# A change to a kernel

A Trainium2 kernel in raw Bass. Each change is traced through the code before it is run; then its result is given, and at the end why.

## The inputs

From the reference program:

~~~python
kernel_name = 'mk_seq_preln_d1_jaxref_r2_b5c8cb'
~~~

The reference program's inputs, by name, type and shape:

~~~text
L0_attn_x: float32 [4, 2048, 512]
L0_attn_conv_w: float32 [512, 1, 4]
L0_attn_conv_b: float32 [512]
L0_attn_Win: float32 [512, 80]
L0_attn_b_in: float32 [80]
L0_attn_Wout: float32 [16, 512]
L0_attn_b_out: float32 [512]
L0_attn_A_log: float32 [16]
L0_ffn_w_router: float32 [512, 64]
L0_ffn_b_router: float32 [64]
L0_ffn_we_gate: float32 [64, 512, 256]
L0_ffn_we_up: float32 [64, 512, 256]
L0_ffn_we_down: float32 [64, 256, 512]
L0_ffn_ws_gate: float32 [512, 256]
L0_ffn_ws_up: float32 [512, 256]
L0_ffn_ws_down: float32 [256, 512]
~~~

## The kernel

This version passes the check below. Parts that the changes do not touch are left out, as marked.

~~~python
from contextlib import ExitStack
import concourse.bass as bass
from concourse import mybir
ALU = mybir.AluOpType
ACT = mybir.ActivationFunctionType
AX = mybir.AxisListType
F32 = mybir.dt.float32
F32R = mybir.dt.float32r
BF16 = mybir.dt.bfloat16
I32 = mybir.dt.int32
U32 = mybir.dt.uint32
P = 128
B, L, D = 4, 2048, 512
T = B * L
# ... lines 15 to 17 left out
E, F, TOPK = 64, 256, 8
FC = F // P
GROUPS, TOP_GROUPS = 8, 4
GSIZE = E // GROUPS
# ... lines 22 to 24 left out
ROW = D + E
# ... lines 26 to 28 left out
TILES = T * TOPK // P + E
SUB = 4
WSLOTS = 4
UNROLL = 8
# ... lines 33 to 35 left out
def after(eng, sem, count):
    if not isinstance(count, int) or count > 0:
        eng.wait_ge(sem, count)
def peeled(eng, n, body):
    body(0)
    with eng.Fori(1, n - 1) as i:
        body(i)
    body(n - 1)
def constants(nc, k):
    with ExitStack() as ctx:
        fill = ctx.enter_context(nc.sbuf_tensor("fill", [P, SLOTS // P], I32))
# ... lines 47 to 54 left out
        def _(pool):
            nc.gpsimd.memset(k.ident[:], 0.0).then_inc(cleared, 1)
            nc.gpsimd.memset(k.tri[:], 1.0).then_inc(cleared, 1)
            nc.gpsimd.memset(k.ones[:], 1.0)
# ... lines 59 to 62 left out
            nc.gpsimd.iota(k.slot_base_i[:], [[REGION, E]], base=SLOT0, channel_multiplier=0).then_inc(made, 1)
            nc.gpsimd.iota(k.token_i[:], [[L, SUB]], base=0, channel_multiplier=1).then_inc(made, 1)
            nc.gpsimd.iota(k.tile_i[:], [[P, TILES // P + 1]], base=0, channel_multiplier=1).then_inc(made, 1)
# ... lines 66 to 92 left out
def ssm_inputs(nc, k):
# ... lines 94 to 96 left out
    with ExitStack() as ctx:
        def sb(name, shape, dt=F32):
            return ctx.enter_context(nc.sbuf_tensor(name, shape, dt))
        def ps(name, shape, dt=F32):
            return ctx.enter_context(nc.psum_tensor(name, shape, dt))
        def sem(name):
            return ctx.enter_context(nc.semaphore("a_" + name))
# ... lines 104 to 122 left out
        w_loaded = sem("w_loaded")
# ... lines 124 to 143 left out
        def _(sp):
            sp.dma_start(win[:], k.Win.rearrange("(c p) n -> p c n", p=P)).then_inc(w_loaded, 16)
            sp.dma_start(taps[:], k.conv_w.rearrange("(c p) o t -> p c (o t)", p=P)).then_inc(w_loaded, 16)
            with nc.allow_non_contiguous_dma(reason="512 biases"):
                sp.dma_start(conv_b[:], k.conv_b.rearrange("(c p) -> p c", p=P)).then_inc(w_loaded, 16)
            for j in range(2):
                sp.dma_start(b_pair[0:N_STATE, j:j + 1], k.b_in[0:N_STATE].unsqueeze(1)).then_inc(w_loaded, 16)
            sp.dma_start(b_pair[N_STATE:PROJ, :], k.b_in[N_STATE:5 * N_STATE].rearrange("(n j) -> n j", j=2)) \
                .then_inc(w_loaded, 16)
# ... lines 153 to 167 left out
        def _(v):
            v.sem_inc(normed, SUB)
# ... lines 170 to 174 left out
            v.wait_ge(w_loaded, 16 * 6)
# ... lines 176 to 192 left out
            with v.Fori(0, B * QT) as n:
# ... lines 194 to 202 left out
                for s in range(SUB):
                    v.wait_ge(turned_done, SUB * n + s + 1)
                    nc.vector.tensor_scalar(xn[:, s, :], x_in[:, s, :], moments[:, s, 0:1], rstd[:, s:s + 1],
                                            ALU.subtract, ALU.mult).then_inc(normed, 1)
        @block.tensor
        def _(pe):
            pe.sem_inc(turned_done, SUB)
            pe.sem_inc(product_done, QT)
# ... lines 211 to 239 left out
        def _(act):
            act.sem_inc(xnT_ready, SUB)
            act.sem_inc(proj_ready, 2)
# ... lines 243 to 252 left out
            def keep_product(b, q):
                act.wait_ge(product_done, QT * b + q + 1 + QT)
                if q == 0:
                    after(act, proj_stored, 32 * b)
                nc.scalar.activation(proj[:, QL * q:QL * (q + 1)], product[q % 2][:], ACT.Identity,
                                     bias=bias[:]).then_inc(proj_ready, 1)
            def batch(b):
# ... lines 260 to 265 left out
                nc.scalar.copy(proj[0:PROJ, L - 1:L], b48[:]).then_inc(last_set, 1)
# ... lines 267 to 270 left out
def scan_states(nc, k):
    R = B * N_STATE
    with ExitStack() as ctx:
        def sb(name, shape, dt=F32):
            return ctx.enter_context(nc.sbuf_tensor("s_" + name, shape, dt))
        def sem(name):
            return ctx.enter_context(nc.semaphore("s_" + name))
        part = sb("part", [R, 3, 2, L])
# ... lines 279 to 302 left out
        delta, bm, cm = (part[:, j, 0, :] for j in range(3))
        @block.sync
        def _(sp):
            for b in range(B):
                sp.dma_start(a_log[N_STATE * b:N_STATE * (b + 1), :], k.A_log.unsqueeze(1)).then_inc(loaded, 16)
            for half in range(2):
                for b in range(B):
                    sp.dma_start(part[N_STATE * b:N_STATE * (b + 1), 0, half, :],
                                 k.proj[b, half, 0:N_STATE, :]).then_inc(loaded, 16)
            for j in (1, 2):
                for half in range(2):
                    for b in range(B):
                        sp.dma_start(part[N_STATE * b:N_STATE * (b + 1), j, half, :],
                                     k.proj[b, half, N_STATE * j:N_STATE * (j + 1), :]).then_inc(loaded_bc, 16)
        @block.gpsimd
        def _(pool):
# ... lines 319 to 322 left out
            for x in (1, 2):
                nc.gpsimd.tensor_tensor(part[:, x, 0, :], part[:, x, 0, :], part[:, x, 1, :],
# ... lines 325 to 339 left out
        def _(v):
            v.wait_ge(loaded, 16 * 3 * B)
            nc.vector.tensor_tensor(delta, delta, part[:, 0, 1, :], ALU.add).then_inc(delta_ready, 1)
            v.wait_ge(exp_ready, 1)
            nc.vector.tensor_scalar(is_big[:], e_a[:], A_EPS, None, ALU.is_ge)
            nc.vector.tensor_scalar(is_small[:], e_a[:], A_EPS, None, ALU.is_lt)
# ... lines 346 to 361 left out
            nc.vector.scalar_tensor_tensor(out=t0[:], in0=delta, scalar=0.0, in1=t4[:], op0=ALU.max,
                                           op1=ALU.subtract).then_inc(softplus_ready, 1)
# ... lines 364 to 388 left out
def token_tiles(nc, k):
    G = L // P
    R = B * N_STATE + 1
    with ExitStack() as ctx:
        def sb(name, shape, dt=F32):
            return ctx.enter_context(nc.sbuf_tensor("t_" + name, shape, dt))
        def ps(name, shape, dt=F32):
            return ctx.enter_context(nc.psum_tensor("t_" + name, shape, dt))
        def sem(name):
            return ctx.enter_context(nc.semaphore("t_" + name))
        w_gu = sb("w_gu", [P, 2, DC, F])
        w_down = sb("w_down", [P, FC, D])
        w_r = sb("w_r", [P, DC, 2, E])
# ... lines 402 to 416 left out
        scores = sb("scores", [P, 2, SUB, E])
        biased = sb("biased", [P, SUB, E])
# ... lines 419 to 434 left out
        masked = sb("masked", [P, SUB, E])
        top = sb("top", [P, SUB, TOPK])
        struck = sb("struck", [P, SUB, E])
        chosen = sb("chosen", [P, SUB, E], BF16)
        picked = sb("picked", [P, SUB, E])
        total = sb("total", [P, SUB])
        weights = sb("weights", [P, SUB, E])
        slot = sb("slot", [P, SUB, E])
        key = sb("key", [P, SUB, E])
# ... lines 444 to 448 left out
        ps_r = ps("ps_r", [P, SUB, 2 * E])
# ... lines 450 to 452 left out
        ps_rank = ps("ps_rank", [P, SUB + 1, E])
        w_loaded = sem("w_loaded")
        x_loaded = [sem(f"x_loaded{i}") for i in range(SUB)]
        chs_ready = sem("chs_ready")
        y_done = sem("y_done")
# ... lines 458 to 467 left out
        gu_done = sem("gu_done")
# ... lines 469 to 486 left out
        def walk(eng, step):
# ... lines 488 to 496 left out
            with eng.Fori(2, G // 2 - 1) as n:
# ... lines 498 to 500 left out
        def _(sp):
            for j, w in enumerate((k.ws_gate, k.ws_up)):
                sp.dma_start(w_gu[:, j, :, :], w.rearrange("(p c) f -> p c f", c=DC)).then_inc(w_loaded, 16)
            sp.dma_start(w_down[:], k.ws_down.rearrange("(p c) d -> p c d", c=FC)).then_inc(w_loaded, 16)
            for j in range(2):
                sp.dma_start(w_r[:, :, j, :], k.w_router.rearrange("(p c) e -> p c e", c=DC)).then_inc(w_loaded, 16)
# ... lines 507 to 546 left out
        def _(pool):
            def deviation(g):
                pool.wait_ge(var_ready, g + 1)
                after(pool, normed, SUB * g)
                nc.gpsimd.tensor_tensor(rstd[:], var_eps[:], k.nhalf[:], ALU.pow).then_inc(rstd_ready, 1)
            def scatter(g, half, tiles):
                pool.wait_ge(idx_ready, g + 1)
                pool.sem_inc(scatter_begun, 1)
                for s in tiles:
                    for j in range(TOPK):
                        pool.indirect_dma_start(k.slots, bass.IndirectOffsetOnAxis(slot_idx[:, half, s, j:j + 1], 0),
# ... lines 558 to 572 left out
        def _(pe):
            pe.sem_inc(xt_done, 2 * SUB)
            pe.sem_inc(gu_done, 2)
            pe.sem_inc(ht_done, 2)
            pe.sem_inc(o_done, 2)
            def ssm_out(g, half, s):
# ... lines 579 to 581 left out
                nc.tensor.matmul(ps_y[:], chs[:, half, :], k.wout[:, s, :], start=True, stop=True).then_inc(y_done, 1)
# ... lines 583 to 590 left out
            def gate_up(g, s):
# ... lines 592 to 597 left out
                last.then_inc(gu_done, 1)
# ... lines 599 to 622 left out
            def rank(g):
                pe.wait_ge(chosen_ready, g + 1)
                pe.wait_ge(rank_read, g + 1)
                for s in range(SUB + 1):
                    for t in range(min(s + 1, SUB)):
                        last = nc.tensor.matmul(ps_rank[:, s, :], (k.tri if t == s else k.ones)[:], chosen[:, t, :],
# ... lines 629 to 652 left out
            pe.wait_ge(w_loaded, 16 * 5)
# ... lines 654 to 661 left out
        def _(act):
            act.sem_inc(xT_ready, 1)
            act.sem_inc(scored, SUB)
            act.sem_inc(hT_ready, 1)
            def copy_states(g, half):
                after(act, y_done, SUB * (g - 1))
                nc.scalar.copy(chs[:, half, :], k.states[:, bass.ds(P * g, P)]).then_inc(chs_ready, 1)
            def normalize(g, half, s):
                if s == 0:
                    act.wait_ge(shift_ready, g + 1)
                    after(act, xn_stored[half], 8 * SUB * (g - half))
# ... lines 673 to 675 left out
            def keep_x(g, s):
                i = SUB * g + s
                act.wait_ge(xt_done, i + 1 + 2 * SUB)
                act.wait_ge(gu_done, i + 1)
                nc.scalar.copy(xT[:, s % 2], ps_x[:]).then_inc(xT_ready, 1)
            def sigmoid(g, s):
                i = SUB * g + s
                act.wait_ge(gu_done, i + 3)
                act.wait_ge(h_made, i + 1)
                nc.scalar.activation(sig[:, s % 2, :], ps_gu[s % 2][:, 0, :], ACT.Sigmoid).then_inc(sig_ready, 1)
            def score(g, half, s):
                i = SUB * g + s
                act.wait_ge(r_done, i + 1)
                if s == 0:
                    after(act, weights_ready, g - 1)
                nc.scalar.activation(scores[:, half, s, :], ps_r[:, s, 0:E], ACT.Sigmoid).then_inc(scored, 1)
            def keep_h(g, s):
# ... lines 693 to 695 left out
                nc.scalar.copy(hT[:, s % 2], ps_h[:]).then_inc(hT_ready, 1)
# ... lines 697 to 724 left out
        def _(v):
            v.sem_inc(x1_made, SUB)
            v.sem_inc(h_made, 2)
            v.sem_inc(out_made, 1)
            v.sem_inc(rank_read, 1)
            nc.vector.memset(ones8[:], 1.0)
            def residual(g, half, s):
                v.wait_ge(y_done, SUB * g + s + 1)
                v.wait_ge(x_loaded[s], 16 * g + 16)
                nc.vector.tensor_tensor(x1[:, half, s, :], x_in[:, s, :], ps_y[:], ALU.add).then_inc(x1_made, 1)
            def spread(g, half, tiles):
                v.drain()
                for s in tiles:
# ... lines 738 to 756 left out
            def finish(g, half, s):
                i = SUB * g + s
                v.wait_ge(o_done, i + 3)
                after(v, out_stored[s], 16 * g)
                nc.vector.tensor_tensor(y_out[:, s, :], x1[:, half, s, :], ps_o[:], ALU.add).then_inc(out_made, 1)
            def group_scores(g, half):
                v.wait_ge(scored, SUB * (g + 1) + SUB)
                nc.vector.tensor_tensor(biased[:], scores[:, half], k.router_bias[:].unsqueeze(1).to_broadcast(
                    [P, SUB, E]), ALU.add)
# ... lines 766 to 818 left out
            def weigh(g, half):
# ... lines 820 to 826 left out
                nc.vector.reciprocal(total[:], total[:])
                v.drain()
                after(v, weights_stored, 16 * SUB * g)
                nc.vector.scalar_tensor_tensor(out=weights[:], in0=picked[:], scalar=ROUTED_SCALE,
                                               in1=total[:].unsqueeze(2).to_broadcast([P, SUB, E]),
                                               op0=ALU.mult, op1=ALU.mult).then_inc(weights_ready, 1)
            def place(g, half):
                v.wait_ge(rank_done, g + 1)
                nc.vector.tensor_tensor(slot[:], ps_rank[:, 0:SUB, :],
                                        k.slot_next[:].unsqueeze(1).to_broadcast([P, SUB, E]), ALU.add)
                v.drain()
                nc.vector.tensor_tensor(key[:], slot[:], chosen[:], ALU.mult)
                nc.vector.tensor_tensor(k.slot_next[:], k.slot_next[:], ps_rank[:, SUB, :],
                                        ALU.add).then_inc(rank_read, 1)
                v.drain()
                for s in range(SUB):
                    nc.vector.max(key8[:, s, :], key[:, s, :])
                v.drain()
                after(v, scattered[half], 8 * SUB * TOPK * (g - half))
                nc.vector.tensor_copy(slot_idx[:, half], key8[:])
                nc.vector.tensor_copy(token_idx[:, half], k.token_f[:])
                v.drain()
                nc.vector.tensor_scalar(k.token_f[:], k.token_f[:], float(P), None, ALU.add).then_inc(idx_ready, 1)
            def step(g, half, s, behind, ahead):
                if s < 2 and ahead >= 1:
                    for t in (2 * s, 2 * s + 1):
                        residual(g + 1, 1 - half, t)
                    spread(g + 1, 1 - half, (2 * s, 2 * s + 1))
                if s == 1 and ahead >= 1:
                    variance()
                if s == 2 and ahead >= 1:
                    shifts(g + 1)
                if s == 0 and behind >= 2:
                    place(g - 2, half)
                hidden(g, s)
                if behind >= 1:
                    if s == 0:
                        group_scores(g - 1, 1 - half)
                    elif s == 1:
                        open_groups()
                    elif s == 2:
                        choose(g - 1)
                    else:
                        weigh(g - 1, 1 - half)
                if s > 0:
                    finish(g, half, s - 1)
                elif behind >= 1:
                    finish(g - 1, 1 - half, SUB - 1)
            for s in range(SUB):
                residual(0, 0, s)
            spread(0, 0, range(SUB))
            variance()
            shifts(0)
            walk(v, step)
            finish(G - 1, 1, SUB - 1)
            place(G - 2, 0)
            group_scores(G - 1, 1)
            open_groups()
            choose(G - 1)
            weigh(G - 1, 1)
            place(G - 1, 1)
def tile_table(nc, k):
    Q = TILES // P + 1
    with ExitStack() as ctx:
        def sb(name, shape, dt=F32):
            return ctx.enter_context(nc.sbuf_tensor("q_" + name, shape, dt))
        count = sb("count", [P, E])
        ones = sb("ones", [P, E])
        begun_i = sb("begun_i", [P, E], I32)
        tiles = sb("tiles", [P, E])
        used = sb("used", [P, E])
        upto = sb("upto", [P, E])
        last = sb("last", [P, 1])
        this = sb("this", [P, Q])
        before = sb("before", [P, Q])
        expert = sb("expert", [P, Q])
        order = sb("order", [P, Q])
        order_before = sb("order_before", [P, Q])
        first = sb("first", [P, Q])
        order_i = sb("order_i", [P, Q], I32)
# ... lines 907 to 916 stand in the diff
        ps_ids = [ctx.enter_context(nc.psum_tensor(f"q_ps_ids{q}", [P, P], F32)) for q in range(Q)]
        made = ctx.enter_context(nc.semaphore("q_made"))
        stored = ctx.enter_context(nc.semaphore("q_stored"))
        rows_ready = ctx.enter_context(nc.semaphore("q_rows_ready"))
        lists_loaded = [ctx.enter_context(nc.semaphore(f"q_lists_loaded{q}")) for q in range(Q)]
        lists_ready = ctx.enter_context(nc.semaphore("q_lists_ready"))
        ids_turned = ctx.enter_context(nc.semaphore("q_ids_turned"))
        block = ctx.enter_context(nc.Block())
        @block.vector
        def _(v):
            nc.vector.memset(ones[:], 1.0)
            nc.vector.tensor_tensor(count[:], k.slot_next[:], k.slot_base[:], ALU.subtract)
            v.drain()
            nc.vector.tensor_scalar(begun_i[:], count[:], float(P - 1), None, ALU.add)
            v.drain()
            nc.vector.tensor_scalar(begun_i[:], begun_i[:], P.bit_length() - 1, None, ALU.logical_shift_right)
            v.drain()
            nc.vector.tensor_copy(tiles[:], begun_i[:])
            v.drain()
# ... lines 936 to 941 stand in the diff
            nc.vector.tensor_scalar(this[:], k.tile_f[:], last[:], None, ALU.min)
            nc.vector.tensor_scalar(before[:], before[:], last[:], None, ALU.min)
            nc.vector.tensor_scalar(alive[:], k.tile_f[:], last[:], None, ALU.is_le)
            v.drain()
            for q in range(Q):
                for j, (tile, what, of) in enumerate(((this, expert, ones), (this, order, used),
# ... lines 948 to 954 stand in the diff
            nc.vector.scalar_tensor_tensor(out=start[:], in0=start[:], scalar=float(P), in1=before[:], op0=ALU.mult,
                                           op1=ALU.add)
            v.drain()
            nc.vector.tensor_tensor(start[:], start[:], alive[:], ALU.mult)
            nc.vector.tensor_copy(order_i[:], order[:])
            nc.vector.tensor_tensor(order_before[:], order_before[:], order[:], ALU.not_equal)
            nc.vector.tensor_scalar(before[:], k.tile_f[:], 0.0, None, ALU.is_equal)
            v.drain()
            nc.vector.tensor_scalar(list_row[:], start[:], 1.0 / P, float((E * REGION + SLOT0) // P), ALU.mult,
                                    ALU.add).then_inc(rows_ready, 1)
            nc.vector.tensor_tensor(first[:], first[:], k.tile_f[:], ALU.subtract)
            nc.vector.tensor_scalar(place_i[:], order_i[:], WSLOTS - 1, None, ALU.bitwise_and)
            nc.vector.tensor_tensor(new[:], order_before[:], before[:], ALU.max)
            v.drain()
            nc.vector.tensor_tensor(first[:], first[:], alive[:], ALU.mult)
            nc.vector.tensor_copy(place[:], place_i[:])
            nc.vector.scalar_tensor_tensor(out=new[:], in0=expert[:], scalar=2.0, in1=new[:], op0=ALU.mult, op1=ALU.add)
            v.drain()
# ... lines 973 to 978 stand in the diff
                v.wait_ge(lists_loaded[q], 16)
                nc.vector.tensor_copy(lists_f[:, q, :], lists[:, q, :]).then_inc(lists_ready, 1)
            for q in range(Q):
                v.wait_ge(ids_turned, q + 1)
                nc.vector.tensor_copy(k.tile_ids[:, q, :], ps_ids[q][:])
        @block.gpsimd
        def _(pool):
            pool.wait_ge(rows_ready, 1)
            for q in range(Q):
                pool.indirect_dma_start(lists[:, q, :], None, k.slots.rearrange("(r c) o -> r (c o)", c=P),
                                        bass.IndirectOffsetOnAxis(list_row[:, q:q + 1], 0)) \
                    .then_inc(lists_loaded[q], 16)
        @block.tensor
        def _(pe):
            for q in range(Q):
                pe.wait_ge(lists_ready, q + 1)
                nc.tensor.transpose(ps_ids[q][:], lists_f[:, q, :], k.ident[:]).then_inc(ids_turned, 1)
        @block.sync
        def _(sp):
            sp.wait_ge(made, 1)
            sp.dma_start(k.table.rearrange("(q p) f -> p q f", p=P), table[:]).then_inc(stored, 16)
            sp.wait_ge(stored, 16)
            sp.dma_start(k.tiles[:], k.table.rearrange("t f -> (t f)").unsqueeze(0)).then_inc(stored, 16)
            sp.wait_ge(stored, 32)
# ... lines 1003 to 1009 stand in the diff
            return ctx.enter_context(nc.sbuf_tensor("e_" + name, shape, dt))
        def ps(name, shape, dt=F32):
            return ctx.enter_context(nc.psum_tensor("e_" + name, shape, dt))
        def sem(name):
            return ctx.enter_context(nc.semaphore("e_" + name))
        W = 2 * DC * F + FC * D
        DOWN = 2 * DC * F
        w_raw = sb("w_raw", [P, 2, W])
        w_high = sb("w_high", [P, WSLOTS, W], F32R)
        w_low = sb("w_low", [P, WSLOTS, W], F32R)
        x_ids = sb("x_ids", [P, UNROLL], U32)
        y_ids = sb("y_ids", [P, UNROLL], U32)
        x = sb("x", [P, XS, ROW])
        weight = sb("weight", [P, XS])
        xT_high = sb("xT_high", [P, 2, DC, P], F32R)
        xT_low = sb("xT_low", [P, 2, DC, P], F32R)
        silu = sb("silu", [P, 2, F])
        h = sb("h", [P, 2, F])
        hT_high = sb("hT_high", [P, 2, FC, P], F32R)
        hT_low = sb("hT_low", [P, 2, FC, P], F32R)
        y = sb("y", [P, YS, D])
        ps_x = [ps(f"ps_x{i}", [P, DC, P]) for i in range(2)]
# ... lines 1032 to 1038 stand in the diff
        retired = sem("retired")
        pool_begun = sem("pool_begun")
        sp_begun = sem("sp_begun")
        act_begun = sem("act_begun")
        dve_begun = sem("dve_begun")
# ... lines 1044 to 1050 stand in the diff
        gu_done = sem("gu_done")
        silu_ready = sem("silu_ready")
        h_made = sem("h_made")
        ht_done = sem("ht_done")
        hT_high_ready = sem("hT_high_ready")
        hT_low_ready = sem("hT_low_ready")
        y_done = sem("y_done")
        y_made = sem("y_made")
        block = ctx.enter_context(nc.Block())
        def walk(eng, step):
            for s in range(UNROLL):
                step(s, s)
            with eng.Fori(1, TILES // UNROLL - 1) as n:
                for s in range(UNROLL):
                    step(UNROLL * n + s, s)
            for s in range(UNROLL):
                step(TILES - UNROLL + s, s)
# ... lines 1068 to 1074 stand in the diff
                self.eng, self.held = eng, [None] * UNROLL
            def load(self, i, s):
                if exists(i):
                    word = entry(self.eng, i, 0, 2 * WSLOTS * E - 1)
                    self.held[s % UNROLL] = [self.eng.snap(word & (WSLOTS - 1)), word]
            def place(self, s):
                return self.held[s][0]
            def is_new(self, s):
                return (self.held[s][1] & WSLOTS) > 0
            def expert(self, s):
                return self.held[s][1] // (2 * WSLOTS)
        def split_weights(eng, words, s, move):
            half = eng.snap(words.place(s) & 1)
            with eng.If(words.is_new(s)):
                move(half, words.place(s))
        @block.sync
        def _(sp):
            words = Words(sp)
            def load_weights(i, s):
# ... lines 1094 to 1105 stand in the diff
            def step(i, s):
                if exists(i - RETIRE):
                    retire(i - RETIRE, (s - RETIRE) % UNROLL)
                if exists(i + AHEAD_W):
                    load_weights(i + AHEAD_W, (s + AHEAD_W) % UNROLL)
            sp.sem_inc(retired, 1)
            for i in range(AHEAD_W):
                load_weights(i, i)
            walk(sp, step)
            for i in range(RETIRE, 0, -1):
                retire(TILES - i, UNROLL - i)
        @block.gpsimd
        def _(pool):
            def gather(i, s):
                pool.wait_ge(ids_ready, i + 1)
                after(pool, xt_done, i - XS + 1)
                after(pool, weight_ready, i - XS + 1)
                pool.sem_inc(pool_begun, 1)
                pool.indirect_dma_start(x[:, s % XS, :], None, k.rows, bass.IndirectOffsetOnAxis(x_ids[:, s:s + 1], 0)) \
                    .then_inc(gathered[s % XS], 16)
            def add(i, s):
                first = entry(pool, i, 1, TILES)
                pool.wait_ge(y_made, i + 1)
                pool.wait_ge(retired, first)
                pool.sem_inc(pool_begun, 1)
                pool.indirect_dma_start(k.out, bass.IndirectOffsetOnAxis(y_ids[:, s:s + 1], 0), y[:, s % YS, :], None,
                                        compute_op=ALU.add).then_inc(added[s % YS], 16)
            def step(i, s):
                if exists(i + AHEAD_X):
                    gather(i + AHEAD_X, (s + AHEAD_X) % UNROLL)
                if exists(i - 2):
                    add(i - 2, (s - 2) % UNROLL)
            for i in range(AHEAD_X):
                gather(i, i)
            walk(pool, step)
            for i in (2, 1):
                add(TILES - i, UNROLL - i)
            for j in range(YS):
                pool.wait_ge(added[j], 16 * TILES // YS)
        @block.tensor
        def _(pe):
            words = Words(pe)
            def turn_x(i, s):
                pe.wait_ge(gathered[s % XS], 16 // XS * (i - s % XS) + 16)
                after(pe, xT_low_ready, i - 1)
                chunks = x[:, s % XS, 0:D].rearrange("p (q c) -> p c q", c=DC)
                for c in range(DC):
                    last = nc.tensor.transpose(ps_x[s % 2][:, c, :], chunks[:, c, :], k.ident[:])
                last.then_inc(xt_done, 1)
            def gate_up(i, s):
# ... lines 1156 to 1162 stand in the diff
                for x, w in ((xT_high, high), (xT_high, low), (xT_low, high)):
                    if x is xT_low:
                        pe.wait_ge(xT_low_ready, i + 1)
                    for c in range(DC):
                        last = nc.tensor.matmul(ps_gu[s % 2][:], x[:, s % 2, c, :], w[:, c], start=(n == 0),
                                                stop=(n == 3 * DC - 1))
                        n += 1
                last.then_inc(gu_done, 1)
            def down(i, s):
# ... lines 1172 to 1177 stand in the diff
                for x, w in ((hT_high, high), (hT_high, low), (hT_low, high)):
                    if x is hT_low:
                        pe.wait_ge(hT_low_ready, i + 1)
                    for c in range(FC):
                        last = nc.tensor.matmul(ps_y[s % 2][:], x[:, s % 2, c, :], w[:, c], start=(n == 0),
                                                stop=(n == 3 * FC - 1))
                        n += 1
                last.then_inc(y_done, 1)
            def turn_h(i, s):
                pe.wait_ge(h_made, i + 1)
                after(pe, hT_low_ready, i - 1)
                chunks = h[:, s % 2, :].rearrange("p (q c) -> p c q", c=FC)
                for c in range(FC):
                    last = nc.tensor.transpose(ps_h[s % 2][:, c, :], chunks[:, c, :], k.ident[:])
                last.then_inc(ht_done, 1)
            def step(i, s):
                if s == 0:
                    words.load(i - 2, s - 2)
                    words.load(i - 1, s - 1)
                    words.load(i, s)
                if exists(i + 1):
                    turn_x(i + 1, (s + 1) % UNROLL)
                gate_up(i, s)
                if s + 1 < UNROLL:
                    words.load(i + 1, s + 1)
                if exists(i - 1):
                    turn_h(i - 1, (s - 1) % UNROLL)
                if exists(i - 2):
                    down(i - 2, (s - 2) % UNROLL)
            turn_x(0, 0)
            walk(pe, step)
            turn_h(TILES - 1, UNROLL - 1)
            for i in (2, 1):
                down(TILES - i, UNROLL - i)
# ... lines 1212 to 1226 stand in the diff
                after(act, gu_done, i - 1)
                nc.scalar.copy(xT_high[:, s % 2], ps_x[s % 2][:]).then_inc(xT_high_ready, 1)
                after(act, y_made, i - XS + 1)
                nc.scalar.copy(weight[:, s % XS:s % XS + 1], x[:, s % XS, bass.ds(e + D, 1)]).then_inc(weight_ready, 1)
            def activate(i, s):
                act.wait_ge(gu_done, i + 1)
                after(act, h_made, i - 1)
                nc.scalar.activation(silu[:, s % 2, :], ps_gu[s % 2][:, 0, :], ACT.Silu).then_inc(silu_ready, 1)
            def keep_h(i, s):
                act.wait_ge(ht_done, i + 1)
                after(act, y_done, i - 1)
                nc.scalar.copy(hT_high[:, s % 2], ps_h[s % 2][:]).then_inc(hT_high_ready, 1)
            def take_ids(i, s):
                nc.scalar.copy(x_ids[:, s:s + 1], all_ids[:, bass.ds(i, 1)]).then_inc(ids_ready, 1)
# ... lines 1241 to 1246 stand in the diff
                    keep_x(i + 1, (s + 1) % UNROLL)
                activate(i, s)
# ... lines 1249 to 1273 stand in the diff
                nc.vector.tensor_tensor(xT_low[:, s % 2], ps_x[s % 2][:], xT_high[:, s % 2].bitcast(F32),
                                        ALU.subtract).then_inc(xT_low_ready, 1)
            def keep_h_low(i, s):
                v.wait_ge(hT_high_ready, i + 1)
                after(v, y_done, i - 1)
                nc.vector.tensor_tensor(hT_low[:, s % 2], ps_h[s % 2][:], hT_high[:, s % 2].bitcast(F32),
                                        ALU.subtract).then_inc(hT_low_ready, 1)
            def hidden(i, s):
                v.wait_ge(silu_ready, i + 1)
                after(v, ht_done, i - 1)
                nc.vector.tensor_tensor(h[:, s % 2, :], silu[:, s % 2, :], ps_gu[s % 2][:, 1, :],
                                        ALU.mult).then_inc(h_made, 1)
            def scale(i, s):
                v.wait_ge(y_done, i + 1)
                v.wait_ge(weight_ready, i + 1)
                after(v, added[s % YS], 16 // YS * (i - s % YS))
                nc.vector.tensor_copy(y_ids[:, s:s + 1], all_ids[:, bass.ds(i, 1)])
# ... lines 1291 to 1297 stand in the diff
                if exists(i - 1):
# ... lines 1299 to 1309 stand in the diff
            for i in (2, 1):
                scale(TILES - i, UNROLL - i)
def program(nc, x, conv_w, conv_b, Win, b_in, Wout, b_out, A_log, w_router, b_router,
            we_gate, we_up, we_down, ws_gate, ws_up, ws_down, out):
    with ExitStack() as ctx:
        def sb(name, shape, dt=F32):
            return ctx.enter_context(nc.sbuf_tensor(name, shape, dt))
        k = Shared()
        k.x_blocks = x.rearrange("b (j p) d -> b j p d", p=P)
        k.conv_w = conv_w
        k.conv_b = conv_b
        k.Win = Win
        k.b_in = b_in
        k.Wout = Wout
        k.b_out = b_out
        k.A_log = A_log
        k.w_router = w_router
        k.b_router = b_router
        k.we_gate = we_gate
        k.we_up = we_up
        k.we_down = we_down
        k.ws_gate = ws_gate
        k.ws_up = ws_up
        k.ws_down = ws_down
        k.out = out
# ... lines 1335 to 1341 stand in the diff
        k.nhalf = sb("nhalf", [P, SUB])
        k.euler = sb("euler", [P, 1])
        k.slot_base_i = sb("slot_base_i", [P, E], I32)
        k.slot_base = sb("slot_base", [P, E])
        k.slot_next = sb("slot_next", [P, E])
        k.token_i = sb("token_i", [P, SUB], I32)
        k.token_f = sb("token_f", [P, SUB])
        k.tile_i = sb("tile_i", [P, TILES // P + 1], I32)
        k.tile_f = sb("tile_f", [P, TILES // P + 1])
# ... lines 1351 to 1357 stand in the diff
        scan_states(nc, k)
        token_tiles(nc, k)
        tile_table(nc, k)
        expert_tiles(nc, k)
_INS = ["L0_attn_x", "L0_attn_conv_w", "L0_attn_conv_b", "L0_attn_Win", "L0_attn_b_in", "L0_attn_Wout", "L0_attn_b_out",
        "L0_attn_A_log", "L0_ffn_w_router", "L0_ffn_b_router", "L0_ffn_we_gate", "L0_ffn_we_up", "L0_ffn_we_down",
        "L0_ffn_ws_gate", "L0_ffn_ws_up", "L0_ffn_ws_down"]
def kernel(**inputs):
    import numpy as np
    import concourse.bacc as bacc
    from concourse.bass_utils import run_bass_kernel_spmd
    nc = bacc.Bacc("TRN2", target_bir_lowering=False, num_devices=1)
    arrays, args = {}, []
    for name in _INS:
        a = np.ascontiguousarray(inputs[name])
        arrays["in_" + name] = a
        args.append(nc.dram_tensor("in_" + name, a.shape, mybir.dt.from_np(a.dtype), kind="ExternalInput").ap())
    args.append(nc.dram_tensor("out_0", (T + P, D), F32, kind="ExternalOutput").ap())
    program(nc, *args)
    result = run_bass_kernel_spmd(nc, [arrays], core_ids=[0])
    return result.results[0]["out_0"][:T].reshape(B, L, D)
~~~

## The check

Each version is built for the chip and then run in the instruction-level simulator with its race detector on. The run must end, and the outputs must be finite and agree with the reference within bounds. A version can fail by a data race, a semaphore race, a deadlock, NaN or inf, wrong values, a read of memory that it has not written, or a refusal by the build. The simulator fills memory that was never written with NaN and refuses most reads of bytes that still belong to an earlier tile.

## Change 1, to the kernel above

~~~diff
--- before.py
+++ after.py
@@ -907,10 +907,14 @@
         place_i = sb("place_i", [P, Q], I32)
         place = sb("place", [P, Q])
         new = sb("new", [P, Q])
-        scrap = sb("scrap", [P, 4 * Q, E])
+        scrap = sb("scrap", [P, 5 * Q, E])
         alive = sb("alive", [P, Q])
         start = sb("start", [P, Q])
-        table = sb("table", [P, Q, 2], I32)
+        order_of = sb("order_of", [P, E])
+        two_before = sb("two_before", [P, Q])
+        freed = sb("freed", [P, Q])
+        reused = sb("reused", [P, Q])
+        table = sb("table", [P, Q, 3], I32)
         list_row = sb("list_row", [P, Q], U32)
         lists = sb("lists", [P, Q, P], U32)
         lists_f = sb("lists_f", [P, Q, P])
@@ -936,6 +940,7 @@
             nc.vector.tensor_scalar(used[:], tiles[:], 1.0, None, ALU.min)
             nc.vector.tensor_tensor_scan(upto[:], ones[:], tiles[:], 0.0, ALU.mult, ALU.add)
             v.drain()
+            nc.vector.tensor_tensor_scan(order_of[:], ones[:], used[:], 0.0, ALU.mult, ALU.add)
             nc.vector.tensor_scalar(last[:], upto[:, E - 1:E], -1.0, None, ALU.add)
             nc.vector.tensor_scalar(before[:], k.tile_f[:], -1.0, None, ALU.add)
             v.drain()
@@ -948,7 +953,15 @@
                                                       (before, order_before, used), (this, first, tiles))):
                     nc.vector.scalar_tensor_tensor(out=scrap[:, 4 * q + j, :], in0=upto[:], scalar=tile[:, q:q + 1],
                                                    in1=of[:], op0=ALU.is_le, op1=ALU.mult, accum_out=what[:, q:q + 1])
-            v.drain()
+            nc.vector.tensor_tensor(order_of[:], order_of[:], used[:], ALU.subtract)
+            v.drain()
+            nc.vector.tensor_scalar(two_before[:], order[:], -2.0, None, ALU.add)
+            nc.vector.tensor_scalar(reused[:], order[:], 2.0, None, ALU.is_ge)
+            v.drain()
+            for q in range(Q):
+                nc.vector.scalar_tensor_tensor(out=scrap[:, 4 * Q + q, :], in0=order_of[:],
+                                               scalar=two_before[:, q:q + 1], in1=tiles[:], op0=ALU.is_lt,
+                                               op1=ALU.mult, accum_out=freed[:, q:q + 1])
             nc.vector.tensor_tensor(start[:], k.tile_f[:], first[:], ALU.subtract)
             nc.vector.tensor_scalar(before[:], expert[:], float(REGION), float(-E * REGION), ALU.mult, ALU.add)
             v.drain()
@@ -973,6 +986,8 @@
             nc.vector.scalar_tensor_tensor(out=table[:, :, 0], in0=new[:], scalar=float(WSLOTS), in1=place[:],
                                            op0=ALU.mult, op1=ALU.add)
             nc.vector.scalar_tensor_tensor(out=table[:, :, 1], in0=first[:], scalar=1.0, in1=k.tile_f[:],
+                                           op0=ALU.add, op1=ALU.add)
+            nc.vector.scalar_tensor_tensor(out=table[:, :, 2], in0=freed[:], scalar=1.0, in1=reused[:],
                                            op0=ALU.add, op1=ALU.add)
             v.drain().then_inc(made, 1)
             for q in range(Q):
@@ -1003,7 +1018,8 @@
 def expert_tiles(nc, k):
     XS, YS = 8, 8
     AHEAD_IDS, AHEAD_X = 7, 5
-    AHEAD_W, AHEAD_SPLIT = 4, 2
+    AHEAD_W, AHEAD_SPLIT = 7, 3
+    WS = 8
     RETIRE = 3
     with ExitStack() as ctx:
         def sb(name, shape, dt=F32):
@@ -1032,7 +1048,7 @@
         ps_gu = [ps(f"ps_gu{i}", [P, 2, F]) for i in range(2)]
         ps_h = [ps(f"ps_h{i}", [P, FC, P]) for i in range(2)]
         ps_y = [ps(f"ps_y{i}", [P, D]) for i in range(2)]
-        w_loaded = [sem(f"w_loaded{i}") for i in range(4)]
+        w_loaded = [sem(f"w_loaded{i}") for i in range(WS)]
         ids_ready = sem("ids_ready")
         gathered = [sem(f"gathered{i}") for i in range(XS)]
         added = [sem(f"added{i}") for i in range(YS)]
@@ -1044,7 +1060,7 @@
         xt_done = sem("xt_done")
         PARTS = (slice(0, DOWN), slice(DOWN, W))
         w_high_ready = [sem(f"w_high_ready{part}") for part in range(2)]
-        w_low_ready = sem("w_low_ready")
+        w_low_ready = [sem(f"w_low_ready{part}") for part in range(2)]
         xT_high_ready = sem("xT_high_ready")
         xT_low_ready = sem("xT_low_ready")
         weight_ready = sem("weight_ready")
@@ -1068,7 +1084,8 @@
         def exists(i):
             return not isinstance(i, int) or 0 <= i < TILES
         def entry(eng, i, field, most):
-            return eng.value_load(k.tiles[0:1, bass.ds(2 * i + field, 1)], min_val=field, max_val=most)
+            return eng.value_load(k.tiles[0:1, bass.ds(3 * i + field, 1)], min_val=min(field, 1),
+                                  max_val=most)
         all_ids = k.tile_ids[:].rearrange("p q t -> p (q t)")
         class Words:
             def __init__(self, eng):
@@ -1094,12 +1111,12 @@
                 words.load(i, s)
                 e = sp.snap(words.expert(s), min_val=0, max_val=E - 1)
                 half = sp.snap(words.place(s) & 1)
-                after(sp, w_low_ready, i - 1)
+                sp.wait_ge(w_low_ready[1], entry(sp, i, 2, TILES + 2))
                 sp.sem_inc(sp_begun, 1)
                 for at, w in ((0, k.we_gate), (DC * F, k.we_up), (DOWN, k.we_down)):
                     sp.dma_start(w_raw[:, bass.ds(half, 1), at:at + DC * F],
                                  w[bass.ds(e, 1)].rearrange("o (p c) f -> p o (c f)", p=P),
-                                 cond=words.is_new(s)).then_inc(w_loaded[s % 4], 16)
+                                 cond=words.is_new(s)).then_inc(w_loaded[s % WS], 16)
             def retire(i, s):
                 sp.wait_ge(added[s % YS], 16 // YS * (i - s % YS) + 16)
                 sp.sem_inc(retired, 1)
@@ -1156,7 +1173,7 @@
                 place = words.place(s)
                 high, low = (w[:, bass.ds(place, 1), 0:DOWN].rearrange("p o (j c f) -> p c (o j) f", j=2, c=DC)
                              for w in (w_high, w_low))
-                pe.wait_ge(w_low_ready, i + 1)
+                pe.wait_ge(w_low_ready[0], i + 1)
                 pe.wait_ge(xT_high_ready, i + 1)
                 after(pe, h_made, i - 1)
                 n = 0
@@ -1172,6 +1189,7 @@
                 place = words.place(s)
                 high, low = (w[:, bass.ds(place, 1), DOWN:W].rearrange("p o (c d) -> p c (o d)", c=FC)
                              for w in (w_high, w_low))
+                pe.wait_ge(w_low_ready[1], i + 2)
                 pe.wait_ge(hT_high_ready, i + 1)
                 after(pe, y_made, i - 1)
                 n = 0
@@ -1212,15 +1230,17 @@
         @block.scalar
         def _(act):
             words = Words(act)
-            def split_high(i, s):
-                words.load(i, s)
-                act.wait_ge(w_loaded[s % 4], 12 * (i - s % 4) + 48)
-                after(act, y_done, i - WSLOTS + 1)
-                for part in range(2):
-                    act.sem_inc(act_begun, 1)
-                    split_weights(act, words, s, lambda half, place: nc.scalar.copy(
-                        w_high[:, bass.ds(place, 1), PARTS[part]], w_raw[:, bass.ds(half, 1), PARTS[part]]))
-                    act.drain().then_inc(w_high_ready[part], 1)
+            def split_high(i, s, part):
+                if part == 0:
+                    words.load(i, s)
+                    act.wait_ge(w_loaded[s % WS], 48 // WS * (i - s % WS) + 48)
+                    after(act, gu_done, i - WSLOTS + 1)
+                else:
+                    after(act, y_done, i - WSLOTS + 1)
+                act.sem_inc(act_begun, 1)
+                split_weights(act, words, s, lambda half, place: nc.scalar.copy(
+                    w_high[:, bass.ds(place, 1), PARTS[part]], w_raw[:, bass.ds(half, 1), PARTS[part]]))
+                act.drain().then_inc(w_high_ready[part], 1)
             def keep_x(i, s):
                 e = act.snap(words.expert(s), min_val=0, max_val=E - 1)
                 act.wait_ge(xt_done, i + 1)
@@ -1241,6 +1261,7 @@
             def step(i, s):
                 if s == 0:
                     words.load(i + 1, s + 1)
+                    words.load(i + 2, s + 2)
                 if exists(i + AHEAD_IDS):
                     take_ids(i + AHEAD_IDS, (s + AHEAD_IDS) % UNROLL)
                 if exists(i + 1):
@@ -1249,25 +1270,28 @@
                 if exists(i - 1):
                     keep_h(i - 1, (s - 1) % UNROLL)
                 if exists(i + AHEAD_SPLIT):
-                    split_high(i + AHEAD_SPLIT, (s + AHEAD_SPLIT) % UNROLL)
+                    split_high(i + AHEAD_SPLIT, (s + AHEAD_SPLIT) % UNROLL, 0)
+                if exists(i + AHEAD_SPLIT - 2):
+                    split_high(i + AHEAD_SPLIT - 2, (s + AHEAD_SPLIT - 2) % UNROLL, 1)
             for i in range(AHEAD_IDS):
                 take_ids(i, i)
             for i in range(AHEAD_SPLIT):
-                split_high(i, i)
+                split_high(i, i, 0)
+                if i < AHEAD_SPLIT - 2:
+                    split_high(i, i, 1)
             keep_x(0, 0)
             walk(act, step)
             keep_h(TILES - 1, UNROLL - 1)
         @block.vector
         def _(v):
             words = Words(v)
-            def split_low(i, s):
-                for part in range(2):
-                    v.wait_ge(w_high_ready[part], i + 1)
-                    v.sem_inc(dve_begun, 1)
-                    split_weights(v, words, s, lambda half, place: nc.vector.tensor_tensor(
-                        w_low[:, bass.ds(place, 1), PARTS[part]], w_raw[:, bass.ds(half, 1), PARTS[part]],
-                        w_high[:, bass.ds(place, 1), PARTS[part]].bitcast(F32), ALU.subtract))
-                v.drain().then_inc(w_low_ready, 1)
+            def split_low(i, s, part):
+                v.wait_ge(w_high_ready[part], i + 1)
+                v.sem_inc(dve_begun, 1)
+                split_weights(v, words, s, lambda half, place: nc.vector.tensor_tensor(
+                    w_low[:, bass.ds(place, 1), PARTS[part]], w_raw[:, bass.ds(half, 1), PARTS[part]],
+                    w_high[:, bass.ds(place, 1), PARTS[part]].bitcast(F32), ALU.subtract))
+                v.drain().then_inc(w_low_ready[part], 1)
             def keep_low(i, s):
                 v.wait_ge(xT_high_ready, i + 1)
                 after(v, gu_done, i - 1)
@@ -1291,7 +1315,10 @@
                 nc.vector.tensor_scalar(y[:, s % YS, :], ps_y[s % 2][:], weight[:, s % XS:s % XS + 1], None,
                                         ALU.mult).then_inc(y_made, 1)
             def step(i, s):
-                words.load(i + AHEAD_SPLIT, s + AHEAD_SPLIT)
+                if s == 0:
+                    words.load(i, s)
+                    words.load(i + 1, s + 1)
+                words.load(i + AHEAD_SPLIT - 1, s + AHEAD_SPLIT - 1)
                 if exists(i + 1):
                     keep_low(i + 1, (s + 1) % UNROLL)
                 hidden(i, s)
@@ -1299,11 +1326,13 @@
                     keep_h_low(i - 1, (s - 1) % UNROLL)
                 if exists(i - 2):
                     scale(i - 2, (s - 2) % UNROLL)
-                if exists(i + AHEAD_SPLIT):
-                    split_low(i + AHEAD_SPLIT, (s + AHEAD_SPLIT) % UNROLL)
-            for i in range(AHEAD_SPLIT):
+                if exists(i + AHEAD_SPLIT - 1):
+                    split_low(i + AHEAD_SPLIT - 1, (s + AHEAD_SPLIT - 1) % UNROLL, 0)
+                split_low(i, s, 1)
+            v.sem_inc(w_low_ready[1], 1)
+            for i in range(AHEAD_SPLIT - 1):
                 words.load(i, i)
-                split_low(i, i)
+                split_low(i, i, 0)
             keep_low(0, 0)
             walk(v, step)
             keep_h_low(TILES - 1, UNROLL - 1)
@@ -1335,7 +1364,7 @@
         k.proj = nc.dram_tensor("ssm_proj", [B, 2, PROJ, L], F32).ap()
         k.rows = nc.dram_tensor("token_rows", [T + P, ROW], F32).ap()
         k.slots = nc.dram_tensor("slot_tokens", [SLOTS, 1], U32).ap()
-        k.table = nc.dram_tensor("tile_table", [(TILES // P + 1) * P, 2], I32).ap()
+        k.table = nc.dram_tensor("tile_table", [(TILES // P + 1) * P, 3], I32).ap()
         k.ident = sb("ident", [P, P])
         k.tri = sb("tri", [P, P], BF16)
         k.ones = sb("ones", [P, P], BF16)
@@ -1351,7 +1380,7 @@
         k.router_bias = sb("router_bias", [P, E])
         k.wout = sb("wout", [B * N_STATE + 1, B, D])
         k.states = sb("states", [B * N_STATE + 1, L])
-        k.tiles = sb("tiles", [1, (TILES // P + 1) * P * 2], I32)
+        k.tiles = sb("tiles", [1, (TILES // P + 1) * P * 3], I32)
         k.tile_ids = sb("tile_ids", [P, TILES // P + 1, P])
         constants(nc, k)
         ssm_inputs(nc, k)
~~~

### Trace

1. The diff, in order.
- `scrap` grows to 5*Q rows. `order_of`, `two_before`, `freed` and `reused` are new, and `table` gets a third field.
- A second scan makes `order_of`.
- `order_of` is made exclusive. `two_before` and Q accumulating instructions make `freed`, and `reused` is made beside them.
- `table[:, :, 2]` = freed + 1 + reused.
- `AHEAD_W` goes 4 to 7, `AHEAD_SPLIT` 2 to 3, `WS = 8`. `w_loaded` becomes 8 semaphores and `w_low_ready` two.
- `entry` has stride 3 and minimum `min(field, 1)`.
- `load_weights` waits on `w_low_ready[1]` for field 2 instead of `after(sp, w_low_ready, i - 1)`.
- `gate_up` waits part 0, `down` waits part 1 at i + 2.
- `split_high` and `split_low` are divided by part. Word loads move. `v.sem_inc(w_low_ready[1], 1)` is added.
- `k.table` and `k.tiles` widen to three fields.

2. Sizes. TILES = 512 + 64 = 576, Q = 5. `k.tiles` goes from 5120 to 7680 bytes. In the expert phase the printed large buffers are w_raw 24576, w_high and w_low 98304, x 18432, the xT pair 8192, silu and h 4096, the hT pair 4096, and y 16384. That makes 174080. Printed shared buffers add about 28.8 KB, giving about 203 KB against about 212,800. The unprinted rest cannot be totalled; growth is small. The largest index is 3*575 + 2 = 1727, below 1920.

3. What is field 2? The inclusive scan of `used` minus `used` gives each used expert its order number. `is_lt` against order - 2, times `tiles`, sums the tiles of orders 0 to order-3. That sum is the first tile of the expert two back. Unused experts have tiles = 0 and add nothing. For order below 2 the field is 1; otherwise it is first + 2. Drains stand between scan, subtract and accumulation, and between `two_before` and its use as a pointer scalar. `freed` is read after later drains. The range 1 to 577 fits `min_val=1` and TILES + 2.

4. Does that wait protect `w_raw`? half = order & 1, so the prior owner is order - 2, and its only reads are at its first tile f. `w_low_ready[1]` starts with 1 and reaches f + 2 after `split_low(f, ., 1)`. Vector took part 0 of f earlier, and each part came after `w_high_ready`, so the ScalarE reads are covered too. The buffer is protected against overwrite.

5. Are `w_high` and `w_low` slots free? Place repeats after four orders, so the last use is at most tile i-4. Part 0 waits gu_done >= i-3 and part 1 waits y_done >= i-3, which are exactly `gate_up(i-4)` and `down(i-4)`. `gate_up(i)` needs part 0 at i+1, and `down(i)` needs part 1 at i+2 including the initial one. These match.

6. Held words. ScalarE at s=0 reloads held[1] and held[2], then part 0 loads held[3] and part 1 uses held[1]. At s=7, part 1 uses held[0], loaded at s=5. Vector at s=0 loads 0, 1 and 2; `split_low(i, s, 1)` at s=7 uses held[7], loaded at s=5. In the last group `exists` skips absent tiles. No stale register is used.

7. Can the split order deadlock? In ScalarE step i, `split_high(i+3, ., 0)` precedes `split_high(i+1, ., 1)`. If tiles i+1, i+2 and i+3 belong to three different used experts and i+1 is a first tile, the load of i+3 waits for `split_low(i+1, ., 1)`. That needs the ScalarE part 1 standing behind the wait for the load: a cycle. It requires two neighbouring experts of a single tile each. The mean is 65536/64/128 = 8 tiles per expert, so this depends on the routing and is not shown for the drawn inputs.

8. `w_loaded` counts. Three DMAs give 48 per tile, and `48 // WS * (i - s % WS) + 48` = 6*(i-s)+48: tile 0 waits 48, tile 8 waits 96, tile 568 waits 3456. The arithmetic agrees. A count is sound only if tile i+8's increments cannot arrive before ScalarE has passed its wait for tile i.

9. A middle trip. At SP step j = i+1, `retire(i-2)` precedes the load of i+8. Retiring i-2 needs `down(i-2)`, which PE issues after `gate_up(i)`, which waited `w_low_ready[0]` >= i+1, hence ScalarE's wait for tile i. For j >= 3 the order holds.

10. The first trips differ. The prologue issues loads 0 to 6. Step 0 has `exists(-3)` false and loads 7. Step 1 has `exists(-2)` false and loads tile 8 on `w_loaded[0]`. Step 2 has `exists(-1)` false and loads tile 9 on `w_loaded[1]`. Only at step 3 is there a `retire(0)`.

11. Does field 2 order load 8? With tile 8 in the first or second used expert, order < 2 and the wait is for 1. `v.sem_inc(w_low_ready[1], 1)` meets it before any split. With about 8 tiles per expert, tiles 8 and 9 are very probably of order 0 or 1. `load_weights` is printed whole across the hunk and has no other wait. The removed `after(sp, w_low_ready, i - 1)` demanded 7 completed splits for tile 8, which used to supply this order.

12. The consequence. ScalarE waits `w_loaded[0]` >= 48 for tile 0. Tile 0 is new, so three weight DMAs of 128 * 1024 * 4 = 512 KiB each are in flight. Tile 8's three DMAs add up to 48 to the same semaphore; a false `cond` must still increment, since the counts depend on it. Nothing orders these after ScalarE's wait. The Trainium skill's DMA page says one issuing queue does not give completion order and that two DMAs in flight on one semaphore can satisfy a count early, so issue order on SP does not close this. Tile 9 against tile 1 has the same flaw on `w_loaded[1]` if tile 1 is new too, so that its DMAs are in flight.

13. Could it surface otherwise? If the early increments really met the wait, ScalarE would read `w_raw` before it landed, a data race or unwritten bytes. The semaphore fault itself exists whatever the DMA timing, because the increments are concurrent with the wait.

14. Weighing. Table arithmetic, slot reuse and word reloads hold. The deadlock needs two adjacent one-tile experts. The missing order between the loads of tiles 8 and 9 and ScalarE's first waits on `w_loaded[0]` and `w_loaded[1]` needs only ordinary routing, and it is met at the start of the expert phase. The forecast is a semaphore race on `w_loaded`, with the deadlock second.

Verdict before the run: it fails with a semaphore race (chance of passing: 15 in 100).

### Result

The version failed with a semaphore race.

~~~text
SemaphoreRace: SP (I-5796) increments semaphore 183:e_w_loaded0 from 48 to 64 and is not ordered after Activation (I-9974)'s wait for it >= 48, which can be met by SP (I-5308) (incremented it to 16), SP (I-5315) (incremented it to 32), SP (I-5322) (incremented it to 48) and also by SP (I-5315) (incremented it to 32), SP (I-5322) (incremented it to 48) and this update: on hardware the wait may pass after either.
~~~

## Trying a fix

Steps 10 to 12 found it: SP I-5796 is tile 8 raising `e_w_loaded0` from 48 to 64; Activation's I-9974 is tile 0's wait, which I-5308, I-5315 and I-5322 should meet. Each `load_weights` must wait until ScalarE has consumed the tile `WS` earlier.

~~~diff
--- before.py
+++ after.py
@@ -1112,4 +1112,5 @@
                 e = sp.snap(words.expert(s), min_val=0, max_val=E - 1)
                 half = sp.snap(words.place(s) & 1)
+                after(sp, w_low_ready[0], i - WS + 1)
                 sp.wait_ge(w_low_ready[1], entry(sp, i, 2, TILES + 2))
                 sp.sem_inc(sp_begun, 1)
~~~

Load 8 now waits for `w_low_ready[0]` >= 1, which follows `w_high_ready[0]` and hence ScalarE's wait for tile 0; load 9 and all later ones likewise. SP cannot block itself: `split_low(i - 8, s, 0)` runs in Vector's step i - 10 and needs only loads already issued. No memory is added. The remaining risk is step 7's deadlock with two neighbouring one-tile experts, which a mean of 8 tiles makes unlikely. Chance of passing: 85 in 100.

The patched version passed the check.

The run confirms that the patched version passes the check; it was not run on a chip. The patch cures the fault. From load 10 on `retire` already gave this order, so the added wait, which every load from 8 on carries, can hold only loads 8 and 9: they may no longer start before Vector's part 0 of tiles 0 and 1. "Vector's step i - 10" is false for those two: the prologue makes those splits. "must wait until ScalarE has consumed" is too strong: passing its wait suffices, and so would the arrival of the three increments which that wait counts.

## Why change 1 failed

The rule, from the message and the DMA page: an increment ordered neither after a wait on the same semaphore nor after the increments which that wait counted may help meet it, and DMAs on one queue need not complete in order. Before the change `after(sp, w_low_ready, i - 1)` supplied the order, the first trips included.

A chip is exposed too: the DMA page reports stale data when two DMAs in flight share a semaphore.

The trace in hindsight. Steps 10 to 12 decided it: the trips without `retire`, the field value 1, and the wait on `w_loaded[0]` that the message names.

Step 8's "only if" is too narrow: an increment ordered after the increments that the wait counted is also safe. Here it was ordered after neither. The reason in step 13, that the increments are concurrent with the wait, leaves out the same half of the rule.

Step 11 rested on a guess about routing ("very probably of order 0 or 1"). The result bears it out for tile 8: order 2 or more would have asked for 2 or more, which follows `split_low(0, 0, 1)` and hence the wait for tile 0. That the message's update is tile 8's first load is inferred from the counts.

Step 12 inferred that a false `cond` still increments; the message does not say whether tile 8's load had a false condition. The pair of tiles 9 and 1 was not run to a message.

The deadlock of step 7 needs two neighbouring one-tile experts. The patched version keeps that order of splits and the field 2 wait, so it has the same exposure; its pass shows only that the check's inputs do not reach it.

To carry over. When the wait in front of a load is replaced, or the loads run further ahead, check for every semaphore of the ring that the next lap's increment is still ordered after the previous lap's wait, or after the increments which that wait counted. Do so especially in the first trips, where guards such as `exists` skip the other waits.
